# A change to a kernel

A Trainium2 kernel in Tile for eight cores. Each change is traced through the code before it is run; then its result is given, and at the end why.

## The inputs

From the reference program:

~~~python
kernel_name = 'mk_conv_seq_d1_conv_nchw512_aa349c'
_drawn_inputs = setup_float32
def setup_float32(seed: int = 0):
    np.random.seed(seed)
    _w = jnp.asarray
    def _rec_inputs():
        import jax
        import jax.numpy as jnp
        _gk = jax.random.key(0)
        x = -0.000125 + 0.9999 * jax.random.normal(jax.random.fold_in(_gk, 1), (4, 512, 128, 128), jnp.float32)
        return x
    x = _rec_inputs()
    def _L0_conv_setup():
        import jax, jax.numpy as jnp
        import numpy as np
        DIM = 512
        NB = 8
        BS = DIM // NB
        MODES = (64, 33)
        LAM = 0.01
        B, H, W = (4, 128, 128)
        def _complex_linear(zr, zi, wr, wi, br, bi):
            yr = jnp.einsum('bhwni,nij->bhwnj', zr, wr) - jnp.einsum('bhwni,nij->bhwnj', zi, wi) + br
            yi = jnp.einsum('bhwni,nij->bhwnj', zr, wi) + jnp.einsum('bhwni,nij->bhwnj', zi, wr) + bi
            return (yr, yi)
        def _softshrink(y, lam):
            return jnp.sign(y) * jnp.maximum(jnp.abs(y) - lam, 0.0)
        key = jax.random.key(0)
        ks = jax.random.split(key, 10)
        f32 = jnp.float32
        return {'x': jax.random.normal(ks[0], (B, DIM, H, W), dtype=f32), 'w1_real': jax.random.normal(ks[1], (NB, BS, BS), dtype=f32) * 0.02, 'w1_imag': jax.random.normal(ks[2], (NB, BS, BS), dtype=f32) * 0.02, 'b1_real': jax.random.normal(ks[3], (NB, BS), dtype=f32) * 0.02, 'b1_imag': jax.random.normal(ks[4], (NB, BS), dtype=f32) * 0.02, 'w2_real': jax.random.normal(ks[5], (NB, BS, BS), dtype=f32) * 0.02, 'w2_imag': jax.random.normal(ks[6], (NB, BS, BS), dtype=f32) * 0.02, 'b2_real': jax.random.normal(ks[7], (NB, BS), dtype=f32) * 0.02, 'b2_imag': jax.random.normal(ks[8], (NB, BS), dtype=f32) * 0.02, 'fuse_w': jax.random.normal(ks[9], (DIM, DIM), dtype=f32) * 0.02}
    _L0_conv_all = _L0_conv_setup()
    _L0_conv_in = {k: v for k, v in _L0_conv_all.items() if k in ('w1_real', 'w1_imag', 'b1_real', 'b1_imag', 'w2_real', 'w2_imag', 'b2_real', 'b2_imag', 'fuse_w', )}
    del _L0_conv_all
    return {
        "x": x,
        "L0_conv_w1_real": _L0_conv_in["w1_real"],
        "L0_conv_w1_imag": _L0_conv_in["w1_imag"],
        "L0_conv_b1_real": _L0_conv_in["b1_real"],
        "L0_conv_b1_imag": _L0_conv_in["b1_imag"],
        "L0_conv_w2_real": _L0_conv_in["w2_real"],
        "L0_conv_w2_imag": _L0_conv_in["w2_imag"],
        "L0_conv_b2_real": _L0_conv_in["b2_real"],
        "L0_conv_b2_imag": _L0_conv_in["b2_imag"],
        "L0_conv_fuse_w": _L0_conv_in["fuse_w"],
    }
def setup_float32(seed=0):
    import zlib
    import numpy as np
    out = dict(_drawn_inputs(seed))
    spreads = {}
    factors = {'L0_conv_w1_real': 8.0,
     'L0_conv_w1_imag': 8.0,
     'L0_conv_b1_real': 8.0,
     'L0_conv_b1_imag': 8.0,
     'L0_conv_w2_real': 8.0,
     'L0_conv_w2_imag': 8.0,
     'L0_conv_b2_real': 8.0,
     'L0_conv_b2_imag': 8.0}
    for name, (base, spread) in spreads.items():
        noise = np.random.default_rng([zlib.crc32(name.encode()), seed]).standard_normal(out[name].shape)
        drawn = base * np.exp(spread * noise) if base else spread * noise
        out[name] = jnp.asarray(drawn.astype(out[name].dtype))
    for name, factor in factors.items():
        out[name] = (out[name] * factor).astype(out[name].dtype)
    return out
def setup_inputs():
    return {k: jnp.asarray(v).astype(jnp.bfloat16) for k, v in setup_float32(0).items()}
~~~

## The kernel

This version passes the check below.

~~~python
from contextlib import ExitStack
import numpy as np
import ml_dtypes
from concourse import bass, mybir
from concourse.libnrt import PhysicalAddress, get_dma_mask_from_physical, logical_to_physical_core_id
ET = mybir.EngineType
ACT = mybir.ActivationFunctionType
ALU = mybir.AluOpType
BF = mybir.dt.bfloat16
F32 = mybir.dt.float32
GROUP = [list(range(8))]
LAM = 0.01
KW, KH = 33, 64
KWP = 5
def input_shard_spec():
    blk = (("core_a", "core_b", "hbm"), None, None)
    bias = (("core_a", "core_b", "hbm"), None)
    return {
        "L0_conv_w1_real": blk, "L0_conv_w1_imag": blk, "L0_conv_w2_real": blk, "L0_conv_w2_imag": blk,
        "L0_conv_b1_real": bias, "L0_conv_b1_imag": bias, "L0_conv_b2_real": bias, "L0_conv_b2_imag": bias,
    }
def _tables():
    n = np.arange(128)
    s = 1.0 / np.sqrt(128.0)
    th = 2 * np.pi * np.outer(n, np.arange(KH)) / 128
    tw = 2 * np.pi * np.outer(n, np.arange(KW)) / 128
    fh = np.concatenate([np.cos(th), -np.sin(th)], 1) * s
    fh2 = np.concatenate([np.concatenate([fh[p::2], fh[p::2]], 0) for p in (0, 1)], 1)
    fw = np.concatenate([np.cos(tw), np.sin(tw)], 1) * s
    ident = np.eye(128)
    c, i = np.cos(th).T * s, np.sin(th).T * s
    gri = np.concatenate([np.concatenate([c, -i], 0), np.concatenate([i, c], 0)], 1)
    gir = np.concatenate([np.concatenate([-i, c], 0), np.concatenate([c, i], 0)], 1)
    iw = np.zeros((128, 128))
    for kw in range(KW):
        a = (1.0 if kw == 0 else 2.0) * s
        iw[2 * kw] = a * np.cos(tw[:, kw])
        iw[2 * kw + 1] = -a * np.sin(tw[:, kw])
    return np.concatenate([fh2, fw, ident, gri, gir, iw], 1).astype(ml_dtypes.bfloat16)
def _phys(arm, rank):
    return logical_to_physical_core_id(arm.logical - arm.logical % 8 + rank, arm.node_id_4)
def _recv_total(arm):
    here = int(arm) % 128
    return sum(bin(get_dma_mask_from_physical(_phys(arm, k), here)).count("1") for k in range(1, 8))
def kernel(tc, ins, outs):
    nc = tc.nc
    out = outs[0]
    x = ins["x"]
    tab_d = nc.inline_tensor(_tables(), name="tab")
    pid = nc.partition_id()
    with ExitStack() as es:
        pool = lambda name, bufs, **k: es.enter_context(tc.tile_pool(name=name, bufs=bufs, **k))
        const = pool("const", 1)
        p_xa = pool("xa", 1)
        p_t1 = pool("t1", 1)
        p_ck = pool("ck", 2)
        p_ex = pool("ex", 1)
        p_xs = pool("xs", 2)
        p_mine = pool("mine", 4)
        ps_a = pool("psa", 4, space=bass.MemoryType.PSUM)
        ps_o = pool("pso", 2, space=bass.MemoryType.PSUM)
        ps_f = pool("psf", 1, space=bass.MemoryType.PSUM)
        tab = const.tile([128, tab_d.shape[1]], BF, name="tabs")
        fh, cw, sw, ident = tab[:, 0:256], tab[:, 256:289], tab[:, 289:322], tab[:, 322:450]
        gri, gir, iw = tab[:, 450:706], tab[:, 706:962], tab[0:80, 962:1090]
        xa_t, xs_t = {}, {}
        NS = 3
        slots_t = [const.tile([128, 7, 1024], BF, name=f"slots{i}") for i in range(NS)]
        dr_t = [const.tile([128, 8, KWP * KH], BF, name=f"dr{i}") for i in range(2)]
        gd_t = [const.tile([80, 16, 512], BF, name=f"gd{i}") for i in range(2)]
        def load_xa(b, n=1):
            xa = p_xa.tile([128, 32, 2, 128], BF, name="xa")
            w = 32 // n
            for g in range(n):
                for half in range(2):
                    nc.sync.dma_start(
                        out=xa[64 * half:64 * half + 64, w * g:w * g + w, :, :].rearrange("p c r w -> p c (r w)"),
                        in_=x[b, bass.ds(pid * 64 + 32 * half + w * g, w), :, :].rearrange("c (p r) w -> p c (r w)", r=2))
            xa_t[b] = xa
        def load_xs(b, gate=False):
            xs = p_xs.tile([128, 4, 2048], BF, name="xs")
            if gate:
                nc.vector.memset(xs[:, :, 0:1], 0.0)
            for ct in range(0, 4, 2):
                nc.sync.dma_start(
                    out=xs[:, ct:ct + 2, :],
                    in_=x[b, 128 * ct:128 * ct + 256, bass.ds(pid * 16, 16), :].rearrange("(t c) h w -> c t (h w)", t=2))
            xs_t[b] = xs
        flip = [0]
        def evict(o, i):
            flip[0] ^= 1
            if flip[0]:
                nc.scalar.copy(out=o, in_=i)
            else:
                nc.vector.tensor_copy(o, i)
        es.enter_context(tc.manual_schedule(engines={ET.PE, ET.Activation, ET.DVE, ET.SP, ET.Pool}))
        cc = es.enter_context(tc.collective(
            replica_groups=GROUP, shared_outs=[t[:] for t in slots_t + dr_t + gd_t], sems=2 * NS + 8))
        s_data, s_credit, s_x1, s_x2 = cc.sems[0:NS], cc.sems[NS:2 * NS], cc.sems[2 * NS:2 * NS + 4], cc.sems[2 * NS + 4:]
        warm = const.tile([128, 1], F32, name="warm")
        nc.vector.memset(warm[:], 0.0)
        nc.scalar.activation(warm[:], warm[:], ACT.Gelu)
        nc.sync.dma_start(out=tab[:, 0:256], in_=tab_d[:, 0:256])
        load_xa(0, 4)
        nc.sync.dma_start(out=tab[:, 256:1090], in_=tab_d[:, 256:1090])
        w1 = const.tile([128, 128], BF, name="w1")
        w2 = const.tile([128, 128], BF, name="w2")
        bb = const.tile([128, 2], BF, name="bb")
        for w, r, i in ((w1, "L0_conv_w1_real", "L0_conv_w1_imag"), (w2, "L0_conv_w2_real", "L0_conv_w2_imag")):
            nc.gpsimd.dma_start(out=w[0:64, 0:64], in_=ins[r][0, :, :])
            nc.gpsimd.dma_start(out=w[64:128, 64:128], in_=ins[r][0, :, :])
            nc.gpsimd.dma_start(out=w[0:64, 64:128], in_=ins[i][0, :, :])
            nc.gpsimd.dma_start(out=w[64:128, 0:64], in_=ins[i][0, :, :])
        for col, r, i in ((0, "L0_conv_b1_real", "L0_conv_b1_imag"), (1, "L0_conv_b2_real", "L0_conv_b2_imag")):
            nc.gpsimd.dma_start(out=bb[0:64, col:col + 1], in_=ins[r][0, :].unsqueeze(1))
            nc.gpsimd.dma_start(out=bb[64:128, col:col + 1], in_=ins[i][0, :].unsqueeze(1))
        fwt = [p_mine.tile([128, 2, 512], BF, name="mine") for _ in range(2)]
        for t in range(2):
            nc.sync.dma_start(out=fwt[t][:], in_=ins["L0_conv_fuse_w"][256 * t:256 * t + 256, :].rearrange("(t p) c -> p t c", p=128))
        dd = const.tile([128, 8 * KWP, KH], BF, name="dd")
        nc.gpsimd.memset(dd[:], 0.0)
        b1 = const.tile([128, 1], F32, name="b1")
        b2p = const.tile([128, 1], F32, name="b2p")
        b2m = const.tile([128, 1], F32, name="b2m")
        wt = const.tile([128, 4, 512], BF, name="wt")
        wn = const.tile([128, 2, 4, 512], BF, name="wn")
        def prep_small():
            for w in (w1, w2):
                nc.vector.tensor_scalar(out=w[64:128, 0:64], in0=w[64:128, 0:64], scalar1=-1.0, scalar2=None, op0=ALU.mult)
            nc.vector.tensor_copy(b1[:], bb[:, 0:1])
            nc.vector.tensor_scalar(out=b2p[:], in0=bb[:, 1:2], scalar1=-LAM, scalar2=None, op0=ALU.add)
            nc.vector.tensor_scalar(out=b2m[:], in0=bb[:, 1:2], scalar1=LAM, scalar2=None, op0=ALU.add)
        def prep_fuse(cts):
            for ct in cts:
                sl = slice(128 * ct, 128 * ct + 128)
                ps = ps_a.tile([128, 512], F32, name="ps")
                pw = ps_a.tile([128, 512], F32, name="ps")
                for ot in range(4):
                    o = slice(128 * ot, 128 * ot + 128)
                    nc.tensor.matmul(ps[:, o], lhsT=fwt[ot // 2][:, ot % 2, sl], rhs=ident, start=True, stop=True)
                    nc.tensor.matmul(pw[0:64, o], lhsT=fwt[ot // 2][:, ot % 2, 128 * ct + 64:128 * ct + 128], rhs=ident, start=True, stop=True)
                    nc.tensor.matmul(pw[64:128, o], lhsT=fwt[ot // 2][:, ot % 2, 128 * ct:128 * ct + 64], rhs=ident, start=True, stop=True)
                nc.scalar.copy(out=wn[:, 0, ct, :], in_=ps[:])
                nc.vector.tensor_copy(wn[:, 1, ct, :], pw[:])
                nc.scalar.copy(out=wt[:, ct, :], in_=ps[:])
                nc.vector.tensor_tensor(out=wt[:, ct, sl], in0=ps[:, sl], in1=ident, op=ALU.add)
        def s1(b):
            xa = xa_t.pop(b)
            t1 = p_t1.tile([128, KH, 3, 64], BF, name="t1")
            def neg(q):
                nc.vector.tensor_scalar(out=t1[:, :, 2, 8 * q:8 * q + 8], in0=t1[:, :, 0, 8 * q:8 * q + 8], scalar1=-1.0, scalar2=None, op0=ALU.mult)
                nc.vector.tensor_scalar(out=t1[:, :, 2, 32 + 8 * q:40 + 8 * q], in0=t1[:, :, 0, 32 + 8 * q:40 + 8 * q], scalar1=-1.0, scalar2=None, op0=ALU.mult)
            def step(g):
                pa = [ps_a.tile([128, 4, 2, KH], F32, name="ps") for _ in range(2)]
                for j in range(4):
                    for r in range(2):
                        for half in range(2):
                            p = slice(64 * half, 64 * half + 64)
                            nc.tensor.matmul(pa[half][:, j, :, :], lhsT=xa[p, 4 * g + j, r, :], rhs=fh[p, 128 * r:128 * r + 128], start=r == 0, stop=r == 1)
                for half in range(2):
                    c = slice(32 * half + 4 * g, 32 * half + 4 * g + 4)
                    evict(t1[:, :, 0:2, c].rearrange("w k r c -> w r k c"), pa[half][:].rearrange("w c r k -> w r k c"))
                if g % 2:
                    neg(g // 2)
            return t1, [lambda g=g: step(g) for g in range(8)]
        def s2_mlp(b, t1):
            zs, hs = {}, {}
            def s2(g):
                ps = ps_a.tile([128, 8, KW], F32, name="ps")
                z = p_ck.tile([128, 8, KW], BF, name="z", bufs=4)
                for j in range(8):
                    kh = 8 * g + j
                    nc.tensor.matmul(ps[:, j, :], lhsT=t1[:, kh, 0:2, :], rhs=cw, start=True, stop=False)
                    nc.tensor.matmul(ps[:, j, :], lhsT=t1[:, kh, 1:3, :], rhs=sw, start=False, stop=True)
                nc.scalar.copy(out=z[:], in_=ps[:])
                zs[g] = z
            def l1(g):
                ps = ps_a.tile([128, 8, KW], F32, name="ps")
                h = p_ck.tile([128, 8, KW], BF, name="h", bufs=3)
                nc.tensor.matmul(ps[:], lhsT=w1[:], rhs=zs[g][:], start=True, stop=True)
                nc.scalar.activation(h[:], ps[:], ACT.Gelu, bias=b1[:], scale=1.0)
                hs[g] = h
            def l2(g):
                h = hs.pop(g)
                ps = ps_a.tile([128, 8, KW], F32, name="ps")
                r1 = p_ck.tile([128, 8, KW], BF, name="r1", bufs=3)
                r2 = p_ck.tile([128, 8, KW], BF, name="r2", bufs=3)
                nc.tensor.matmul(ps[:], lhsT=w2[:], rhs=h[:], start=True, stop=True)
                nc.scalar.activation(r1[:], ps[:], ACT.Relu, bias=b2p[:], scale=1.0)
                nc.vector.tensor_scalar(out=r2[:], in0=ps[:], scalar1=b2m[:], scalar2=0.0, op0=ALU.add, op1=ALU.min)
                hs["r", g] = r1, r2
            def diff(g):
                r1, r2 = hs["r", g]
                nc.vector.tensor_tensor(out=r2[:], in0=r2[:], in1=zs.pop(g)[:], op=ALU.subtract)
            def total(g):
                r1, r2 = hs.pop(("r", g))
                nc.vector.tensor_tensor(out=dd[:, 0:KW, 8 * g:8 * g + 8].rearrange("c w h -> c h w"), in0=r1[:], in1=r2[:], op=ALU.add)
            def step(i):
                if i < 8:
                    s2(i)
                if 0 <= i - 1 < 8:
                    l1(i - 1)
                if 0 <= i - 2 < 8:
                    l2(i - 2)
                if 0 <= i - 3 < 8:
                    total(i - 3)
                if 0 <= i - 2 < 8:
                    diff(i - 2)
                if i == 9:
                    total(7)
            return [lambda i=i: step(i) for i in range(10)]
        def exchange1(b):
            dr = dr_t[b % 2]
            inc = cc.remote_dma_broadcast_einops(
                dr[:], dd[:].rearrange("p (s k) h -> p s (k h)", s=8), remote_sem=s_x1[b], rearrange="R p S f -> S p R f")
            cc.wait_inc(s_x1[b], inc, acquire=[dr[:]])
        def fuse(b):
            st = {}
            def fstep(k):
                dr = dr_t[b % 2]
                if k == 0:
                    st["gs"] = p_ex.tile([128, KWP * 2, 512], BF, name="gs")
                two = k + 1 < KWP
                px = ps_f.tile([128, 512], F32, name="px")
                py = ps_f.tile([128, 512], F32, name="py")
                lo, hi = slice(0, 64), slice(64, 128)
                for R in range(8):
                    s0, s1_ = slice(k * KH, k * KH + KH), slice((k + 1) * KH, (k + 2) * KH)
                    f = dict(start=R == 0, stop=R == 7)
                    nc.tensor.matmul(px[lo, :], lhsT=dr[lo, R, s0], rhs=wn[lo, R % 2, R // 2, :], **f)
                    nc.tensor.matmul(py[hi, :], lhsT=dr[hi, R, s0], rhs=wn[hi, 1 - R % 2, R // 2, :], **f)
                    if two:
                        nc.tensor.matmul(px[hi, :], lhsT=dr[lo, R, s1_], rhs=wn[lo, R % 2, R // 2, :], **f)
                        nc.tensor.matmul(py[lo, :], lhsT=dr[hi, R, s1_], rhs=wn[hi, 1 - R % 2, R // 2, :], **f)
                f0 = p_ck.tile([128, 512], BF, name="f0")
                nc.scalar.copy(out=f0[lo, :], in_=px[lo, :])
                nc.vector.tensor_copy(f0[hi, :], py[hi, :])
                st[k] = (f0, gri)
                if two:
                    f1 = p_ck.tile([128, 512], BF, name="f1")
                    nc.scalar.copy(out=f1[lo, :], in_=py[lo, :])
                    nc.vector.tensor_copy(f1[hi, :], px[hi, :])
                    st[k + 1] = (f1, gir)
            def gstep(k):
                f, tb = st[k]
                for ri in range(2):
                    ps = ps_a.tile([128, 512], F32, name="ps")
                    nc.tensor.matmul(ps[:], lhsT=tb[:, 128 * ri:128 * ri + 128], rhs=f[:], start=True, stop=True)
                    evict(st["gs"][:, 2 * k + ri, :], ps[:])
            def send():
                gd = gd_t[b % 2]
                inc = cc.remote_dma_broadcast_einops(
                    gd[:], st["gs"][:], remote_sem=s_x2[b], rearrange="R (S a) j o -> S (R j) a o")
                cc.wait_inc(s_x2[b], inc, acquire=[gd[:]])
            F = lambda k: (lambda: fstep(k))
            G = lambda *ks: (lambda: [gstep(k) for k in ks])
            return [F(0), F(2), G(0, 1), F(4), G(2, 3), G(4), send]
        def emit(b):
            st = {}
            def dense(i):
                ot, ch = i // 4, i % 4
                o = slice(128 * ot, 128 * ot + 128)
                ps = ps_o.tile([128, 512], F32, name="po")
                for ct in range(4):
                    nc.tensor.matmul(ps[:], lhsT=wt[:, ct, o], rhs=xs_t[b][:, ct, 512 * ch:512 * ch + 512], start=ct == 0, stop=False)
                st[i] = ps
            def fin(i):
                ot, ch = i // 4, i % 4
                o = slice(128 * ot, 128 * ot + 128)
                gd = gd_t[b % 2]
                if ch % 2 == 0:
                    st["m"] = p_mine.tile([128, 1024], BF, name="mine")
                mine = st["m"]
                ps = st.pop(i)
                for r in range(4):
                    nc.tensor.matmul(ps[:, 128 * r:128 * r + 128], lhsT=gd[:, 4 * ch + r, o], rhs=iw, start=False, stop=r == 3)
                evict(mine[:, 512 * (ch % 2):512 * (ch % 2) + 512], ps[:])
                if ch % 2:
                    gather(b, ot, ch // 2, mine)
            def step(i):
                if i + 1 < 16:
                    dense(i + 1)
                fin(i)
            return [lambda: dense(0)] + [lambda i=i: step(i) for i in range(16)]
        turn = [0]
        def gather(b, ot, hf, mine):
            n = turn[0]
            turn[0] += 1
            slots, data, credit = slots_t[n % NS], s_data[n % NS], s_credit[n % NS]
            for arm in tc.SwitchCoreId([ET.Pool, ET.SP], n=128):
                rank = arm.logical % 8
                here, root = int(arm) % 128, _phys(arm, 0)
                if rank == 0:
                    if n >= NS:
                        for k in range(1, 8):
                            there = _phys(arm, k)
                            pa = PhysicalAddress.from_phys(there, node_id=arm.node_id_4)
                            cc.remote_sem_update(credit, pid=pa.pnc, routing_id=pa.rid, release=[slots[:]] if k == 1 else [],
                                                 dma_engine_mask=get_dma_mask_from_physical(here, there))
                    cc.wait_inc(data, _recv_total(arm), acquire=[slots[:]])
                    for k in range(8):
                        h0 = 16 * k + 8 * hf
                        nc.sync.dma_start(
                            out=out[b, 128 * ot:128 * ot + 128, h0:h0 + 8, :].rearrange("c h w -> c (h w)"),
                            in_=mine[:] if k == 0 else slots[:, k - 1, :])
                else:
                    mask = get_dma_mask_from_physical(here, root)
                    if n >= NS:
                        back = get_dma_mask_from_physical(root, here)
                        cc.wait_inc(credit, bin(back).count("1"), block_collective=True)
                    pa = PhysicalAddress.from_phys(root, node_id=arm.node_id_4)
                    cc.remote_dma(slots[:, rank - 1, :], mine[:], remote_sem=data, pid=pa.pnc, routing_id=pa.rid, dma_engine_mask=mask)
        run = lambda fs: [f() for f in fs]
        def merge(*lists):
            at = sorted((((i + 0.5) / len(l), n, i) for n, l in enumerate(lists) for i in range(len(l))))
            return [lists[n][i] for _, n, i in at]
        t1, st = s1(0)
        run(st)
        prep_small()
        load_xa(1)
        load_xs(0)
        run(s2_mlp(0, t1))
        exchange1(0)
        load_xs(1, gate=True)
        prep_fuse(range(4))
        t1, st = s1(1)
        run(st[0:2])
        run(fuse(0))
        run(st[2:])
        load_xa(2)
        e = emit(0)
        e[0]()
        mid = s2_mlp(1, t1)
        run(mid[0:3])
        run(merge(e[1:5], mid[3:]))
        exchange1(1)
        e = e[5:]
        for b in range(4):
            if b < 3:
                n = len(e)
                run(e[:n - 12])
                e = e[n - 12:]
                run(merge(e[0:5], fuse(b + 1)))
                e = e[5:]
            if b + 2 < 4:
                t1, st = s1(b + 2)
                run(merge(e[0:2], st))
                if b + 3 < 4:
                    load_xa(b + 3)
                load_xs(b + 2)
                run(merge(e[2:4], s2_mlp(b + 2, t1)))
                exchange1(b + 2)
                e = e[4:]
            run(e[:-1])
            e1 = emit(b + 1) if b < 3 else [lambda: None]
            e1[0]()
            run(e[-1:])
            e = e1[1:]
~~~

## The check

Each version is built for the chip and then run in the instruction-level simulator with its race detector on. The run must end, and the outputs must be finite and agree with the reference within bounds. A version can fail by a data race, a semaphore race, a deadlock, NaN or inf, wrong values, a read of memory that it has not written, or a refusal by the build. The simulator fills memory that was never written with NaN and refuses most reads of bytes that still belong to an earlier tile. Tile gives a tile its slot at its first write; tiles of one tag take their slots in the order in which the code first writes them, while other ready work may be reordered; a deadlock over slots is found when the kernel is built. The race detector takes semaphore waits and drains, with what follows from them, as order. Queue order serves between TensorE's matmuls and transposes, except in the row-tile case below; on another engine it does not order a compute instruction's write after an earlier compute instruction's read, whatever the distance. It also counts as data races, when nothing orders them, two engines on one PSUM bank and 32-partition quadrant, reads included; two matmuls from different row tiles of one tiling mode into one bank and quadrant; and two Pool instructions in which different Q7 cores both read or both write the same 16 partitions, the cores being counted from each operand's start partition. A wait on an engine's compute instruction covers its earlier compute instructions. Most reads of SBUF or PSUM bytes last written under another tensor's name are refused, padding included.

## Change 1, to the kernel above

~~~diff
--- before.py
+++ after.py
@@ -95,8 +95,15 @@
                 nc.vector.tensor_copy(o, i)
         es.enter_context(tc.manual_schedule(engines={ET.PE, ET.Activation, ET.DVE, ET.SP, ET.Pool}))
         cc = es.enter_context(tc.collective(
-            replica_groups=GROUP, shared_outs=[t[:] for t in slots_t + dr_t + gd_t], sems=2 * NS + 8))
-        s_data, s_credit, s_x1, s_x2 = cc.sems[0:NS], cc.sems[NS:2 * NS], cc.sems[2 * NS:2 * NS + 4], cc.sems[2 * NS + 4:]
+            replica_groups=GROUP, shared_outs=[t[:] for t in slots_t + dr_t + gd_t], sems=2 * NS + 8 + 4 + 2 + 1))
+        s_data, s_credit, s_x1, s_x2 = cc.sems[0:NS], cc.sems[NS:2 * NS], cc.sems[2 * NS:2 * NS + 4], cc.sems[2 * NS + 4:2 * NS + 8]
+        l_data, l_x, l_credit = cc.sems[2 * NS + 8:2 * NS + 12], cc.sems[2 * NS + 12:2 * NS + 14], cc.sems[2 * NS + 14]
+        BL = nc.gpsimd.remote_dma_broadcast_local_sem_inc
+        open_x = []
+        def settle_x():
+            while open_x:
+                sem, src = open_x.pop()
+                cc.wait_inc(sem, BL, acquire_for_writing=[src], block_collective=True)
         warm = const.tile([128, 1], F32, name="warm")
         nc.vector.memset(warm[:], 0.0)
         nc.scalar.activation(warm[:], warm[:], ACT.Gelu)
@@ -211,8 +218,10 @@
             return [lambda i=i: step(i) for i in range(10)]
         def exchange1(b):
             dr = dr_t[b % 2]
+            settle_x()
             inc = cc.remote_dma_broadcast_einops(
-                dr[:], dd[:].rearrange("p (s k) h -> p s (k h)", s=8), remote_sem=s_x1[b], rearrange="R p S f -> S p R f")
+                dr[:], dd[:].rearrange("p (s k) h -> p s (k h)", s=8), remote_sem=s_x1[b], rearrange="R p S f -> S p R f", local_sem=l_x[0])
+            open_x.append((l_x[0], dd[:]))
             cc.wait_inc(s_x1[b], inc, acquire=[dr[:]])
         def fuse(b):
             st = {}
@@ -249,8 +258,10 @@
                     evict(st["gs"][:, 2 * k + ri, :], ps[:])
             def send():
                 gd = gd_t[b % 2]
+                settle_x()
                 inc = cc.remote_dma_broadcast_einops(
-                    gd[:], st["gs"][:], remote_sem=s_x2[b], rearrange="R (S a) j o -> S (R j) a o")
+                    gd[:], st["gs"][:], remote_sem=s_x2[b], rearrange="R (S a) j o -> S (R j) a o", local_sem=l_x[1])
+                open_x.append((l_x[1], st["gs"][:]))
                 cc.wait_inc(s_x2[b], inc, acquire=[gd[:]])
             F = lambda k: (lambda: fstep(k))
             G = lambda *ks: (lambda: [gstep(k) for k in ks])
@@ -283,20 +294,27 @@
                 fin(i)
             return [lambda: dense(0)] + [lambda i=i: step(i) for i in range(16)]
         turn = [0]
+        LAG = 2
+        mines = []
         def gather(b, ot, hf, mine):
             n = turn[0]
             turn[0] += 1
+            mines.append(mine)
             slots, data, credit = slots_t[n % NS], s_data[n % NS], s_credit[n % NS]
             for arm in tc.SwitchCoreId([ET.Pool, ET.SP], n=128):
                 rank = arm.logical % 8
                 here, root = int(arm) % 128, _phys(arm, 0)
                 if rank == 0:
+                    masks = [get_dma_mask_from_physical(here, _phys(arm, k)) for k in range(1, 8)]
                     if n >= NS:
+                        if n > NS:
+                            cc.wait_inc(l_credit, sum(bin(m).count("1") for m in masks), block_collective=True)
                         for k in range(1, 8):
-                            there = _phys(arm, k)
-                            pa = PhysicalAddress.from_phys(there, node_id=arm.node_id_4)
+                            pa = PhysicalAddress.from_phys(_phys(arm, k), node_id=arm.node_id_4)
                             cc.remote_sem_update(credit, pid=pa.pnc, routing_id=pa.rid, release=[slots[:]] if k == 1 else [],
-                                                 dma_engine_mask=get_dma_mask_from_physical(here, there))
+                                                 dma_engine_mask=masks[k - 1], local_sem=l_credit)
+                        if n == 31:
+                            cc.wait_inc(l_credit, sum(bin(m).count("1") for m in masks), block_collective=True)
                     cc.wait_inc(data, _recv_total(arm), acquire=[slots[:]])
                     for k in range(8):
                         h0 = 16 * k + 8 * hf
@@ -308,8 +326,14 @@
                     if n >= NS:
                         back = get_dma_mask_from_physical(root, here)
                         cc.wait_inc(credit, bin(back).count("1"), block_collective=True)
+                    if n >= LAG:
+                        cc.wait_inc(l_data[(n - LAG) % 4], bin(mask).count("1"), acquire_for_writing=[mines[n - LAG][:]], block_collective=True)
                     pa = PhysicalAddress.from_phys(root, node_id=arm.node_id_4)
-                    cc.remote_dma(slots[:, rank - 1, :], mine[:], remote_sem=data, pid=pa.pnc, routing_id=pa.rid, dma_engine_mask=mask)
+                    cc.remote_dma(slots[:, rank - 1, :], mine[:], remote_sem=data, pid=pa.pnc, routing_id=pa.rid, dma_engine_mask=mask,
+                                  local_sem=l_data[n % 4])
+                    if n == 31:
+                        for m in (n - 1, n):
+                            cc.wait_inc(l_data[m % 4], bin(mask).count("1"), acquire_for_writing=[mines[m][:]], block_collective=True)
         run = lambda fs: [f() for f in fs]
         def merge(*lists):
             at = sorted((((i + 0.5) / len(l), n, i) for n, l in enumerate(lists) for i in range(len(l))))
@@ -356,3 +380,4 @@
             e1[0]()
             run(e[-1:])
             e = e1[1:]
+        settle_x()
~~~

### Trace

1. The diff in order.
 - The collective asks for `2 * NS + 8 + 4 + 2 + 1` semaphores; `s_x2` gets an upper bound; `l_data`, `l_x`, `l_credit`, `BL`, `open_x` and `settle_x` are new.
 - `exchange1` calls `settle_x()`, gives its broadcast `local_sem=l_x[0]`, and records `dd`.
 - `send` does the same with `l_x[1]` and `st["gs"]`.
 - `gather` keeps `mines`; rank 0 gives its credits `local_sem=l_credit` and waits on it; the other ranks give `remote_dma` `local_sem=l_data[n % 4]` and wait two turns later.
 - A last `settle_x()` follows the loop.

2. Semaphore slices. NS is 3, so the total is 6+8+4+2+1 = 21. `s_data` is 0..2, `s_credit` 3..5, `s_x1` 6..9, `s_x2` 10..13, `l_data` 14..17, `l_x` 18..19, `l_credit` 20. Without its new bound `s_x2` would have run on into the others; it is now exactly four, for b = 0..3. Nothing overlaps. Beside the 256 on the core, of which some are reserved, seven more are a small growth.

3. Is `dd` rewritten while a broadcast still reads it? The writer is `nc.vector.tensor_tensor(out=dd[:, 0:KW, 8 * g:8 * g + 8]...` in `total`. First trip: `exchange1(0)` finds `open_x` empty, sends, and appends `(l_x[0], dd)`. Then `run(fuse(0))` ends in `send`, whose `settle_x()` pops it and waits with `acquire_for_writing=[src]`. The next `total(0)` comes in step 3 of `mid`, run by `merge(e[1:5], mid[3:])`, later in the code.
 Middle: `exchange1(1)` comes before loop trip b=0, where `fuse(1)` settles it; `s2_mlp(2)` follows in the same trip. Trip b=1: `fuse(2)` settles `exchange1(2)`, then `s2_mlp(3)` writes. Last: `fuse(3)` settles `exchange1(3)`, and no write of `dd` follows. Each rewrite has its settle before it, and the named acquire gives the DVE write an order against it.

4. Is the single `gs` slot reused early? `p_ex` has one buffer. `send(0)` appends gs of b=0; `exchange1(1)` settles it; the next gs is first written by `gstep(0)` in `fuse(1)`, afterwards. `send(1)` is settled by `exchange1(2)`, before `fuse(2)`; `send(2)` by `exchange1(3)`, before `fuse(3)`; `send(3)` by the final `settle_x()`. Does a settle touch a gs whose slot has passed on? In each case the following gs has not yet been written, so the tuple names the live tile. The final call is indented inside the `with`, so the pool is open.

5. Do two sends share a count on `l_x`? `l_x[0]` is raised by exchange b and waited for once before exchange b+1, since a send lies between them. `l_x[1]` is raised by send b and waited for by exchange b+1, or at the end for b=3. `open_x` never holds more than one entry. Each wait is for `BL`, the constant named for a broadcast's local increment; its value is not printed. At most one broadcast is outstanding per semaphore, so no other increment can satisfy the wait.

6. `l_data` by hand. There are 4 batches × 4 ot × 2 halves = 32 gathers, n = 0..31. On ranks 1..7: n=0 raises sem 0; n=1 sem 1; n=2 waits on sem 0 and raises sem 2; n=3 waits on sem 1 and raises sem 3; n=4 waits on sem 2, then raises sem 0, already waited for at n=2. Middle n=17: waits on sem 3 for turn 15, raises sem 1, whose turn 13 was settled at n=15. Last n=31: waits on sem 1 for turn 29, raises sem 3, then waits on sem 2 for turn 30 and sem 3 for turn 31. All 32 raises are consumed. Each wait counts the bits of the same `mask` as the send, whose route is fixed per arm. The printed `_recv_total` uses the same count of bits for the receiving side.

7. Is `mine` overwritten while a send reads it? Tag "mine" has four slots. The two fuse-weight tiles take two of them first, and their last readers are in `prep_fuse(range(4))`. In steady state tile n+2 takes the slot of tile n-2. The wait for n-2 stands in `gather(n)`, called from `fin` once tile n is full, before tile n+2 is first written; it has `acquire_for_writing=[mines[n - LAG][:]]`. So the acquire names a tile still in its slot, and the eviction into n+2 is ordered after it. Rank 0 sends nothing from `mine`: its reader is the `nc.sync.dma_start` with `mine[:] if k == 0`, which Tile tracks as an access. The lag of two fits four slots.

8. Could this lag deadlock? The eviction into tile n+2 needs the wait in `gather(n)`, which needs send n-2 to finish, which needs only that DMA to land. Send n-2 was issued after its credit, and its credit depends on rank 0 having stored turn n-5. No wait points forward to tile n+2. `settle_x` likewise waits only for a broadcast already issued. The chain runs backward in program order on every queue.

9. `l_credit` on rank 0: n=3 sends seven credits without a wait; n=4 first waits for the sum of the seven masks, then sends. So 29 credit turns, n=3..31, have 28 waits at n=4..31 and one more after the n=31 sends. No turn is left over. The seven increments mix freely, but only their full sum is waited for, and the next group starts after it. The masks are here-to-k, as the send uses. Might this hold a credit back for ever? The local count needs the semaphore writes to finish, not their receiver to wait, so the new wait does not depend on the peers.

10. Slot reuse at the root. `release=[slots[:]] if k == 1` and `acquire=[slots[:]]` keep their places. The l_credit wait comes before the release, so it only delays credits. Remote writes into `slots` still need the credit after the root's stores of turn n-3.

11. Operands: no new compute operand, PSUM tile or SBUF tile is added, so no bank or space question arises. The calls take a new keyword `local_sem`, and `wait_inc` takes `acquire_for_writing` with `block_collective`; the builder's code for them is not printed. How many units a local completion adds for `remote_dma` and `remote_sem_update` is also not printed; the bit count matches the remote side's convention.

12. Weighing. No fault was found: each local semaphore has one outstanding group, each raise is waited for, and each source is acquired before its rewrite. The riskiest access is the eviction into `mine` of turn n+2 over the source of send n-2, closed by the `l_data[(n - LAG) % 4]` wait in `gather(n)`. What remains is the unprinted unit of the local increments. The forecast is a pass.

Verdict before the run: it passes the check (chance of passing: 79 in 100).

### Result

The version passed the check.

## Why change 1 passed

A near version failed with a semaphore race:

~~~text
concourse.bass_interp.WorkerRaceCondition: Worker process crashed during simulation: 5 (exit code 1), 6 (exit code 1), 7 (exit code 1), 8 (exit code 1)
Worker 5 raised bass_rust.SemaphoreRace: Activation (I-74479) waits for semaphore $115 collective_14_88 >= 16, which can be met by Pool (I-1191) (incremented it to 8), Pool (I-1917) (incremented it to 16) and also by Pool (I-1191) (incremented it to 8), Pool (I-26519) (incremented it to 24): on hardware the wait may pass after either.
(The other workers' errors are in this exception's `raised`, and on stderr.)
~~~

From that version to this one:

~~~diff
--- before.py
+++ after.py
@@ -96,7 +96,7 @@
         es.enter_context(tc.manual_schedule(engines={ET.PE, ET.Activation, ET.DVE, ET.SP, ET.Pool}))
         cc = es.enter_context(tc.collective(
-            replica_groups=GROUP, shared_outs=[t[:] for t in slots_t + dr_t + gd_t], sems=2 * NS + 8 + 3 + 2 + 1))
+            replica_groups=GROUP, shared_outs=[t[:] for t in slots_t + dr_t + gd_t], sems=2 * NS + 8 + 4 + 2 + 1))
         s_data, s_credit, s_x1, s_x2 = cc.sems[0:NS], cc.sems[NS:2 * NS], cc.sems[2 * NS:2 * NS + 4], cc.sems[2 * NS + 4:2 * NS + 8]
-        l_data, l_x, l_credit = cc.sems[2 * NS + 8:2 * NS + 11], cc.sems[2 * NS + 11:2 * NS + 13], cc.sems[2 * NS + 13]
+        l_data, l_x, l_credit = cc.sems[2 * NS + 8:2 * NS + 12], cc.sems[2 * NS + 12:2 * NS + 14], cc.sems[2 * NS + 14]
         BL = nc.gpsimd.remote_dma_broadcast_local_sem_inc
         open_x = []
@@ -328,11 +328,11 @@
                         cc.wait_inc(credit, bin(back).count("1"), block_collective=True)
                     if n >= LAG:
-                        cc.wait_inc(l_data[n % LAG], bin(mask).count("1"), acquire_for_writing=[mines[n - LAG][:]], block_collective=True)
+                        cc.wait_inc(l_data[(n - LAG) % 4], bin(mask).count("1"), acquire_for_writing=[mines[n - LAG][:]], block_collective=True)
                     pa = PhysicalAddress.from_phys(root, node_id=arm.node_id_4)
                     cc.remote_dma(slots[:, rank - 1, :], mine[:], remote_sem=data, pid=pa.pnc, routing_id=pa.rid, dma_engine_mask=mask,
-                                  local_sem=l_data[n % LAG])
+                                  local_sem=l_data[n % 4])
                     if n == 31:
                         for m in (n - 1, n):
-                            cc.wait_inc(l_data[m % LAG], bin(mask).count("1"), acquire_for_writing=[mines[m][:]], block_collective=True)
+                            cc.wait_inc(l_data[m % 4], bin(mask).count("1"), acquire_for_writing=[mines[m][:]], block_collective=True)
         run = lambda fs: [f() for f in fs]
         def merge(*lists):
~~~

The easiest break is the eviction into a `mine` tile. `p_mine` has 4 buffers, so the tile of turn n+4 takes the slot of turn n, and by `acquire_for_writing=[mines[n - LAG][:]]` that eviction itself waits for turn n's local count. This is an engine wait beside the Pool wait in `gather`. With `local_sem=l_data[n % 4]`, the next increment of that semaphore is send n+4, which reads the tile just evicted and so cannot precede it.

The near version used `l_data[n % LAG]`, LAG being 2. Send n+2 could then raise the same semaphore before the eviction into turn n+4's tile had waited, and was not ordered after all the increments that this wait counted. The message fits: an Activation wait for >= 16 can be met by Pool I-1191 and I-1917, or by I-1191 and I-26519.

Likely I-1191 is turn 0's send, I-1917 turn 2's send, and I-26519 the join's padding. By a settled fact of the tools, a dependent after the join waits for the largest count over the arms and the join pads the others, whereas a wait in an arm takes that arm's count. The message does not name these roles. The deciding rule, that different increments must not be able to meet one wait, comes from the message and the check.

The trace in hindsight. The forecast was right.

Step 7 found the risky access and step 6 recounted the semaphores correctly. Its "Each wait counts the bits of the same `mask`" holds for the Pool waits in the arms; the eviction, after the join, waits for the largest count over the arms. Step 6 also rests on the Pool wait, "already waited for at n=2"; that also holds with `n % LAG`, where n=2 waits on sem 0 before raising it, so it does not separate the passing version from the near one. What separates them is the eviction's own wait, after turn n+2's send and before turn n+4's.

Steps 5, 11 and 12 left the unprinted local increments and builder keywords open; the pass settles them for the simulator only. Chip behaviour of either version is not run.

To carry over. When a send's local semaphore guards the rewrite of a rotating buffer, check that its next increment is ordered after the rewriting engine's wait or after all the increments that this wait counts: here the semaphores rotate with the 4 buffers, not with the shorter lag of the Pool wait.
